# A change to a kernel

A Trainium2 kernel in raw Bass. Each change is traced through the code before it is run; then its result is given, and at the end why.

## The inputs

From the reference program:

~~~python
kernel_name = 'mk_flamingo_gated_d1_seqx_r4_667d55'
~~~

The reference program's inputs, by name, type and shape:

~~~text
x: float32 [8, 112, 256]
ctx_1024: float32 [8, 375, 256]
g_xattn: float32 [1]
g_ffn: float32 [1]
L0_xattn_Wq: float32 [256, 256]
L0_xattn_bq: float32 [256]
L0_xattn_Wk: float32 [256, 256]
L0_xattn_bk: float32 [256]
L0_xattn_Wv: float32 [256, 256]
L0_xattn_bv: float32 [256]
L0_xattn_Wo: float32 [256, 256]
L0_xattn_bo: float32 [256]
L0_ffn_gate_w: float32 [256, 8]
L0_ffn_gate_b: float32 [8]
L0_ffn_sw1: float32 [1, 256, 512]
L0_ffn_sb1: float32 [1, 512]
L0_ffn_sw2: float32 [1, 256, 256]
L0_ffn_sb2: float32 [1, 256]
L0_ffn_rw1: float32 [8, 256, 512]
L0_ffn_rb1: float32 [8, 512]
L0_ffn_rw2: float32 [8, 256, 256]
L0_ffn_rb2: float32 [8, 256]
~~~

## The kernel

This version passes the check below. Parts that the changes do not touch are left out, as marked.

~~~python
# ... lines 1 to 6 stand in the diff
ACT = mybir.ActivationFunctionType
AX = mybir.AxisListType
B, S, D = 8, 112, 256
HEADS, HD = 16, 16
KC = D // 128
TOK = B * S
HALF = TOK // 2
G = 4
NG = HEADS // G
E = 9
ER = 8
F = 256
PIECES = 3
PW = 512
# ... lines 21 to 29 stand in the diff
        def sem(name):
            return ctx.enter_context(nc.semaphore(name))
        x_sb = sb("x_sb", [S, B, D])
        w_hi = sb("w_hi", [128, E * PIECES * PW], F32R)
        w_lo = sb("w_lo", [128, E * PIECES * PW], F32R)
        ident = sb("ident", [128, 128])
        ones_r = sb("ones_r", [128, 128], F32R)
        gate_cols = sb("gate_cols", [128, 2])
        tanh_gate = sb("tanh_gate", [128, 2])
# ... lines 39 to 68 left out
        early = att.enter_context(ExitStack())
        xhat = sb("xhat", [S, B, D], scope=early)
        early.close()
# ... lines 72 to 101 stand in the diff
        sc_ps = [grid(bank[n], S, G, S) for n in (0, 1)]
        pT_ps = [grid(bank[n], S, G, S) for n in (2, 3)]
        oT_ps = grid(bank[4], 128, KC, S)
# ... lines 105 to 113 stand in the diff
        s_ctx = [sem(f"ctx_in{n}") for n in range(2)]
        s_raw = [sem(f"raw_in{j}") for j in range(PIECES)]
# ... lines 116 to 122 stand in the diff
        s_q, s_qt = sem("q_projected"), sem("qT_ready")
        s_tg = sem("tanh_gate_ready")
        s_qn = sem("q_now_ready")
        s_vp = sem("v_pad_ready")
        s_kd = [sem(f"k_diag_in{g}") for g in range(NG)]
        s_sc, s_mk, s_sh, s_ex, s_sum = (
            sem("scores_ready"), sem("scores_masked"), sem("scores_shifted"),
            sem("probs_ready"), sem("sums_ready"))
        s_pt, s_pts, s_pv = sem("probs_transposed"), sem("pT_ready"), sem("pv_done")
        s_rs, s_re, s_rt, s_rts = (
            sem("rsum_ready"), sem("rexp_ready"), sem("rsum_transposed"), sem("rT_ready"))
# ... lines 134 to 147 stand in the diff
            return slice(HD * (h % 8), HD * (h % 8) + HD)
        @block.sync
        def _(sp):
# ... lines 151 to 153 left out
            sp.dma_start(bqk_sb[:, :, :], bqk).then_inc(s_small, 16)
            sp.dma_start(bvo_sb[:, :, :], bvo.partition_broadcast(S)).then_inc(s_small, 16)
# ... lines 156 to 173 left out
            with sp.Fori(0, B // 2 - 1) as p:
                for j in range(PIECES):
                    load_weights(2 * p + 1, j)
                for g in range(NG):
                    sp.wait_ge(s_sc, NG * (2 * p + 1) + g + 1)
                    load_keys(p + 1, g)
                    if g:
                        load_weights(2 * p + 2, g - 1)
            for e in (B - 1, B):
                for j in range(PIECES):
# ... lines 184 to 199 stand in the diff
            nc.gpsimd.memset(ident[:, :], 0.0).then_inc(s_const, 1)
            nc.gpsimd.memset(mask[:, :], 0.0).then_inc(s_const, 1)
            pool.wait_ge(s_const, 2)
            nc.gpsimd.affine_select(out=ident[:, :], in_=ident[:, :], compare_op=ALU.not_equal, fill=1.0,
                                    base=0, pattern=[[-1, 128]], channel_multiplier=1).then_inc(s_const, 1)
            nc.gpsimd.affine_select(out=mask[:, :], in_=mask[:, :], compare_op=ALU.is_ge, fill=NEG,
                                    base=0, pattern=[[-1, S]], channel_multiplier=1).then_inc(s_const, 1)
            nc.gpsimd.memset(k_diag[:, :, :, :, :], 0.0).then_inc(s_zero, 1)
            nc.gpsimd.memset(v_pad[:, :, :, :, :], 0.0).then_inc(s_const, 1)
            nc.gpsimd.memset(ones_r[:, :].bitcast(F32), 1.0).then_inc(s_const, 1)
            def split(e, j):
                    at = bass.ds(PW * (PIECES * e + j), PW)
                    pool.wait_ge(s_whi, PIECES * e + j + 1)
                    nc.gpsimd.tensor_tensor(w_lo[:, at], raw[:, j, :], w_hi[:, at], ALU.subtract)\
                        .then_inc(s_wlo, 1)
            def shift(b, g):
                pool.wait_ge(s_mk, NG * b + g + 1)
# ... lines 217 to 222 stand in the diff
                    if g:
                        split(b, g - 1)
            for j in range(PIECES):
# ... lines 226 to 237 stand in the diff
                for k in range(KC):
                    last = nc.tensor.matmul(ps[:, 0:HALF], w[:, k, m * 128:(m + 1) * 128],
# ... lines 240 to 346 left out
            for n in range(2):
                for b in range(4 * n, 4 * n + 4):
                    pe.wait_ge(s_xh, B + b + 1)
                    for k in range(KC):
                        mm = nc.tensor.transpose(bank[2 * n + k][:, (b % 4) * S:(b % 4 + 1) * S],
                                                 x2n[:, b, k * 128:(k + 1) * 128], ident[0:S, 0:S])
# ... lines 353 to 411 stand in the diff
            for n in range(2):
                act.dma_start(ctxT_sb[:, :, n * HALF:(n + 1) * HALF], ctxT[:, :, n * HALF:(n + 1) * HALF])\
# ... lines 414 to 416 left out
            for n in range(2):
                for m in range(KC):
                    t = 2 * n + m
                    act.wait_ge(s_k, t + 1)
                    nc.scalar.activation(kT[:, m, n * HALF:(n + 1) * HALF], bank[t][:, 0:HALF], ACT.Identity,
                                         bias=bqk_sb[:, 1, m:m + 1]).then_inc(s_kt, 1)
# ... lines 423 to 465 left out
            def attend(i, now=True, before=True, more=True, first=False, second=False):
# ... lines 467 to 480 left out
                    act.wait_ge(s_pv, NG * i)
                if now:
# ... lines 483 to 489 stand in the diff
            with act.Fori(2, B - 1) as i:
                attend(i)
            attend(B - 1, more=False)
            attend(B, now=False, more=False)
# ... lines 494 to 527 stand in the diff
                for b in range(B):
                    if times == 0:
                        if b % (B // 2) == 0:
                            dve.wait_ge(s_x[b // (B // 2)], 16)
                        nc.vector.bn_stats(stats[:, b, :], src[:, b, :]).then_inc(s_st, 1)
# ... lines 533 to 600 left out
            dve.wait_ge(s_const, 4)
            attend(0, before=False, last=False, first=True)
            attend(1, last=False, second=True)
            with dve.Fori(2, B) as i:
                attend(i)
# ... lines 606 to 623 stand in the diff
                ins.then_inc(s_chain, 1)
# ... lines 625 to 631 stand in the diff
            step(nc.vector.tensor_reduce(gsum[:, :], pg[:, :, :], AX.X, ALU.max))
            nc.vector.tensor_tensor(pg[:, :, :], pg[:, :, :], over_e(gsum[:, :]), ALU.subtract).then_inc(s_gexp, 1)
# ... lines 634 to 637 left out
            for n in range(2):
# ... lines 639 to 643 left out
                step(nc.vector.tensor_reduce(first[:, :], eq[:, :, :], AX.X, ALU.min))
                step(nc.vector.tensor_tensor(hot[:, n, :, :], eq[:, :, :], over_e(first[:, :]), ALU.is_equal))
# ... lines 646 to 689 stand in the diff
    import concourse.bacc as bacc
    from concourse.bass_utils import run_bass_kernel_spmd
# ... lines 692 to 698 left out
    ctx = a["ctx_1024"][:, :S, :].transpose(2, 0, 1).reshape(D, TOK)
    arrays = {
# ... lines 701 to 705 left out
        "bvo": np.stack([a["L0_xattn_bv"], a["L0_xattn_bo"]]),
        "gates": np.concatenate([a["g_xattn"], a["g_ffn"]]),
# ... lines 708 to 715 stand in the diff
    out = nc.dram_tensor("out", (B, S, D), F32, kind="ExternalOutput").ap()
    block_kernel(nc, *aps, out)
    r = run_bass_kernel_spmd(nc, [{f"in_{n}": v for n, v in arrays.items()}], core_ids=[0])
    return r.results[0]["out"]
~~~

## The check

Each version is built for the chip and then run in the instruction-level simulator with its race detector on. The run must end, and the outputs must be finite and agree with the reference within bounds. A version can fail by a data race, a semaphore race, a deadlock, NaN or inf, wrong values, a read of memory that it has not written, or a refusal by the build. The simulator fills memory that was never written with NaN and refuses most reads of bytes that still belong to an earlier tile.

## Change 1, to the kernel above

~~~diff
--- before.py
+++ after.py
@@ -1,6 +1,9 @@
 from contextlib import ExitStack
 import concourse.bass as bass
 from concourse import mybir
+BF16 = mybir.dt.bfloat16
+I32 = mybir.dt.int32
+U32 = mybir.dt.uint32
 F32 = mybir.dt.float32
 F32R = mybir.dt.float32r
 ALU = mybir.AluOpType
@@ -21,9 +24,12 @@
 EPS = 1e-5
 NEG = -1e30
 LEAST = -3e38
-BIAS_ROWS = E * 2 * F // 128
-BIAS2_ROWS = E * D // 128
-def block_kernel(nc, x, ctxT, wqT, wkT, wvT, woT, bqk, bvo, gates, gate_w, gate_b, w_all, b_all, out):
+PART = 128
+TOP = 2
+NT = TOP * TOK // PART + ER - 1
+NV = 4
+def block_kernel(nc, x, ctxT, wqT, wkT, wvT, woT, bqk, bvo, gates, gate_w, gate_b, w_all, b_routed,
+                 b1_shared, b2_shared, out):
     with ExitStack() as ctx:
         def sb(name, shape, dt=F32, scope=ctx):
             return scope.enter_context(nc.sbuf_tensor(name, shape, dt))
@@ -72,30 +78,88 @@
         probs = sb("probs", [S, NG, G, S], scope=att)
         att.close()
         x2n = sb("x2n", [S, B, D])
-        x2T = sb("x2T", [128, KC, TOK])
-        x2T_hi = sb("x2T_hi", [128, KC, TOK], F32R)
-        x2T_lo = sb("x2T_lo", [128, KC, TOK], F32R)
         gw_sb = sb("gw_sb", [128, KC, ER])
         gb_sb = sb("gb_sb", [S, ER])
-        b_rows = sb("b_rows", [BIAS_ROWS + BIAS2_ROWS, 128])
-        b_rows_hi = sb("b_rows_hi", [BIAS_ROWS + BIAS2_ROWS, 128], F32R)
-        b_rows_lo = sb("b_rows_lo", [BIAS_ROWS + BIAS2_ROWS, 128], F32R)
-        bias = sb("bias", [128, E * (2 * F + D)], F32R)
+        b1s = sb("b1s", [128, 2 * KC])
+        b1s_half = sb("b1s_half", [128, KC])
+        b2s = sb("b2s", [S, D])
+        bias = sb("bias", [128, 2 * F + D], F32R)
         pg = sb("pg", [S, B, ER])
         pg2 = sb("pg2", [S, B, ER])
-        top = sb("top", [S, 2, B])
+        top = sb("top", [S, TOP, B])
         gsum = sb("gsum", [S, B])
         eq = sb("eq", [S, B, ER])
         first = sb("first", [S, B])
-        hot = sb("hot", [S, 2, B, ER])
+        hot = sb("hot", [S, TOP, B, ER])
+        both = sb("both", [S, 2 * B, ER], BF16)
         iota8 = sb("iota8", [S, B, ER])
-        cw = sb("cw", [S, B, E])
-        acc = sb("acc", [S, B, D])
-        th = sb("th", [S, 2, F])
-        ug = sb("ug", [S, 2, F])
-        gg = sb("gg", [S, 2, F])
-        gT_hi = sb("gT_hi", [128, 2, 2, S], F32R)
-        gT_lo = sb("gT_lo", [128, 2, 2, S], F32R)
+        before = sb("before", [S, S], BF16)
+        ones_b = sb("ones_b", [S, 128], BF16)
+        iota_j = sb("iota_j", [128, ER, 7])
+        less = sb("less", [128, ER, ER])
+        iota_t = sb("iota_t", [128, NT, ER])
+        iota_tok = sb("iota_tok", [S, NT])
+        iota_p = sb("iota_p", [S, PART])
+        row8 = sb("row8", [128, 1])
+        dump = sb("dump", [128, 1])
+        cnt_gt = sb("cnt_gt", [128, ER, 7])
+        tiles = sb("tiles", [128, ER])
+        t_less = sb("t_less", [128, ER, ER])
+        tile0 = sb("tile0", [128, ER])
+        tile_e = sb("tile_e", [128, NT])
+        tile_ei = sb("tile_ei", [1, NT + 1], I32)
+        e_hot = sb("e_hot", [128, NT + 1], F32R)
+        slots = sb("slots", [S, B, ER])
+        slot = sb("slot", [S, TOP * B])
+        slot_ti = sb("slot_ti", [S, TOP * B], I32)
+        slot_t = sb("slot_t", [S, TOP * B])
+        slot_p = sb("slot_p", [S, TOP * B])
+        vals = sb("vals", [S, TOP * B, NV])
+        top_hi = sb("top_hi", [S, TOP * B], F32R)
+        slot_w = sb("slot_w", [128, NT + 1])
+        late = sb("late", [128, NT])
+        empty = sb("empty", [128, NT])
+        smap = sb("smap", [128, NV, NT])
+        tok_i = sb("tok_i", [128, NT + 1], U32)
+        row_i = sb("row_i", [128, NT + 1], U32)
+        match = ctx.enter_context(ExitStack())
+        eq_t = sb("eq_t", [S, TOP * B, NT], scope=match)
+        t_ge = sb("t_ge", [128, NT, ER], scope=match)
+        match.close()
+        xg = sb("xg", [128, 2, D])
+        sel_up = sb("sel_up", [128, 2, 1], F32R)
+        sel_down = sb("sel_down", [128, 2, 1], F32R)
+        gT_hi = sb("gT_hi", [128, 2, 2, 128], F32R)
+        gT_lo = sb("gT_lo", [128, 2, 2, 128], F32R)
+        ye = sb("ye", [128, 2, D])
+        split_b = ctx.enter_context(ExitStack())
+        b_raw = sb("b_raw", [ER, 2 * F + D], scope=split_b)
+        b_hi = sb("b_hi", [ER, 2 * F + D], F32R, scope=split_b)
+        b_lo = sb("b_lo", [ER, 2 * F + D], F32R, scope=split_b)
+        slot_e = sb("slot_e", [S, TOP, B, ER], scope=split_b)
+        split_b.close()
+        xT_hi = sb("xT_hi", [128, 2, KC, 128], F32R)
+        xT_lo = sb("xT_lo", [128, 2, KC, 128], F32R)
+        th = sb("th", [128, 2, F])
+        ug = sb("ug", [128, 2, F])
+        gg = sb("gg", [128, 2, F])
+        acc = x2n
+        route = ctx.enter_context(ExitStack())
+        x2T = sb("x2T", [128, KC, TOK], scope=route)
+        x2T_hi = sb("x2T_hi", [128, KC, TOK], F32R, scope=route)
+        x2T_lo = sb("x2T_lo", [128, KC, TOK], F32R, scope=route)
+        g_sh = x2T
+        gs_hi = sb("gs_hi", [128, KC, TOK], F32R, scope=route)
+        gs_lo = sb("gs_lo", [128, KC, TOK], F32R, scope=route)
+        a_sh = sb("a_sh", [128, HALF], scope=route)
+        u_sh = sb("u_sh", [128, HALF], scope=route)
+        b_sh = sb("b_sh", [128, HALF], scope=route)
+        slot_hot = sb("slot_hot", [S, TOP * B, PART], F32R, scope=route)
+        tile_val = sb("tile_val", [S, TOP * B, NV, NT], F32R, scope=route)
+        route.close()
+        y_back = sb("y_back", [S, TOP, B, D])
+        x_rows = nc.dram_tensor("x_rows", [TOK, D], F32, kind="Internal").ap()
+        y_rows = nc.dram_tensor("y_rows", [TOP * TOK + PART, D], F32, kind="Internal").ap()
         bank = [ctx.enter_context(nc.psum_tensor(f"bank{n}", [128, 512], F32)) for n in range(8)]
         def grid(t, p, n, w):
             return t[0:p, 0:n * w].rearrange("p (n w) -> p n w", n=n)
@@ -105,9 +169,13 @@
         rT_ps = grid(bank[5], 128, KC, S)
         y_ps = bank[6][0:S, 0:D]
         h_ps = [bank[n] for n in (0, 1)]
-        gT_ps = [grid(bank[n], 128, 2, S) for n in (2, 3)]
+        xt_ps = [grid(bank[n], 128, KC, 128) for n in (2, 3)]
+        gt_ps = [grid(bank[n], 128, 2, 128) for n in (6, 7)]
         ye_ps = [bank[n] for n in (4, 5)]
         lg_ps = grid(bank[6], S, B, ER)
+        pos_ps = grid(bank[4], S, B, ER)
+        cnt_ps = bank[5][:, 0:ER]
+        map_ps = grid(bank[7], 128, NV, NT)
         s_wk, s_wv, s_wq, s_small, s_b, s_wo = (
             sem(n) for n in ("wk_in", "wv_in", "wq_in", "small_in", "biases_in", "wo_in"))
         s_x = [sem(f"x_in{n}") for n in range(2)]
@@ -116,7 +184,7 @@
         s_const, s_zero = sem("consts_ready"), sem("zeros_ready")
         s_k, s_kt = sem("k_projected"), sem("kT_ready")
         s_v, s_vs = sem("v_projected"), sem("v_ready")
-        s_st2, s_x2hi = sem("meanvars_ready"), sem("x2T_hi_ready")
+        s_st2 = sem("meanvars_ready")
         s_st, s_stats, s_std, s_rstd, s_xh = (
             sem("stats_ready"), sem("meanvar_ready"), sem("std_ready"), sem("rstd_ready"), sem("xhat_ready"))
         s_xt, s_xts = sem("xhat_transposed"), sem("xhatT_ready")
@@ -134,14 +202,29 @@
         s_on, s_y, s_yb, s_x2 = sem("oT_ready"), sem("y_projected"), sem("y_biased"), sem("x2_ready")
         s_whi, s_wlo = sem("w_hi_ready"), sem("w_lo_ready")
         s_brow, s_bias = sem("bias_rows_split"), sem("bias_in")
+        s_fc = sem("expert_consts_ready")
+        s_x2hi, s_x2t32 = sem("x2T_hi_ready"), sem("x2T_ready")
+        s_xr, s_hot, s_pos, s_cnt = sem("x_rows_stored"), sem("hot_ready"), sem("pos_ready"), sem("counts_ready")
+        s_te, s_eh = sem("tile_experts_ready"), sem("e_hot_ready")
+        s_tv, s_map, s_idx = sem("tile_val_ready"), sem("map_ready"), sem("slot_rows_ready")
+        s_us, s_tha, s_aa, s_bb, s_pu = (
+            sem("shared_up"), sem("shared_tanh"), sem("shared_a"), sem("shared_b"), sem("shared_u"))
+        s_gs, s_gsh, s_gsl, s_ys, s_yse = (
+            sem("shared_g"), sem("shared_g_hi"), sem("shared_g_lo"), sem("shared_y"), sem("shared_y_out"))
+        s_xg = [sem(f"x_gathered{n}") for n in range(2)]
+        s_yw = [sem(f"y_scattered{n}") for n in range(2)]
+        s_xtp, s_xth, s_xtl, s_sel = (
+            sem("xg_transposed"), sem("xT_hi_ready"), sem("xT_lo_ready"), sem("sel_ready"))
+        s_xs, s_rsum = sem("shared_added"), sem("routed_summed")
+        s_yback = [sem(f"y_back_in{b}") for b in range(B)]
         s_gl = sem("gate_in")
         s_chain = sem("router_step")
-        s_x2t, s_x2ts, s_x2lo = sem("x2n_transposed"), sem("x2T_ready"), sem("x2T_lo_ready")
-        s_lg, s_cw = sem("logits_ready"), sem("weights_ready")
+        s_x2t, s_x2lo = sem("x2n_transposed"), sem("x2T_lo_ready")
+        s_lg = sem("logits_ready")
         s_gexp = sem("gate_exp_ready")
-        s_h, s_th, s_ug, s_gg, s_gt, s_gth, s_gtl, s_ye, s_acc = (
+        s_h, s_th, s_ug, s_gg, s_gt, s_gth, s_gtl, s_ye, s_yo = (
             sem("h_ready"), sem("tanh_ready"), sem("u_ready"), sem("g_ready"), sem("g_transposed"),
-            sem("gT_hi_ready"), sem("gT_lo_ready"), sem("ye_ready"), sem("acc_ready"))
+            sem("gT_hi_ready"), sem("gT_lo_ready"), sem("ye_ready"), sem("ye_weighted"))
         s_fin, s_out = sem("out_ready"), sem("out_stored")
         block = ctx.enter_context(nc.Block())
         def head_rows(h):
@@ -184,16 +267,29 @@
                     load_weights(e, j)
             sp.wait_ge(s_x2, B)
             sp.wait_ge(s_wlo, PIECES * E)
-            sp.dma_start(b_rows[:, :], b_all).then_inc(s_b, 16)
             sp.dma_start(gw_sb[:, :, :], gate_w).then_inc(s_gl, 16)
             sp.dma_start(gb_sb[:, :], gate_b.partition_broadcast(S)).then_inc(s_gl, 16)
+            sp.dma_start(b_raw[:, :], b_routed).then_inc(s_b, 16)
+            sp.dma_start(b1s[:, :], b1_shared).then_inc(s_b, 16)
+            sp.dma_start(b2s[:, :], b2_shared.partition_broadcast(S)).then_inc(s_b, 16)
+            for n in range(2):
+                half = slice(n * B // 2, (n + 1) * B // 2)
+                sp.wait_ge(s_xh, B + (n + 1) * B // 2)
+                sp.dma_start(x_rows.rearrange("(b s) d -> s b d", s=S)[:, half, :], x2n[:, half, :])\
+                    .then_inc(s_xr, 16)
             sp.wait_ge(s_brow, 2)
-            sp.wait_ge(s_zero, 2)
-            sp.dma_start(bias[0:1, :].bitcast(F32), b_rows_hi[:, :].bitcast(F32)).then_inc(s_bias, 16)
-            sp.dma_start(bias[1:2, :].bitcast(F32), b_rows_lo[:, :].bitcast(F32)).then_inc(s_bias, 16)
+            sp.wait_ge(s_fc, 1)
+            sp.dma_start(bias[0:ER, :].bitcast(F32), b_hi[:, :].bitcast(F32)).then_inc(s_bias, 16)
+            sp.dma_start(bias[ER:2 * ER, :].bitcast(F32), b_lo[:, :].bitcast(F32)).then_inc(s_bias, 16)
+            for n in range(2):
+                sp.wait_ge(s_yw[n], 16 * ((NT + 1 - n) // 2))
+            for b in range(B):
+                sp.dma_start(y_back[:, :, b, :],
+                             y_rows[0:TOP * TOK, :].rearrange("(k b s) d -> s k b d", k=TOP, s=S)[:, :, b, :])\
+                    .then_inc(s_yback[b], 16)
             for b in range(B):
                 sp.wait_ge(s_fin, b + 1)
-                sp.dma_start(out[b], x2n[:, b, :]).then_inc(s_out, 16)
+                sp.dma_start(out[b], acc[:, b, :]).then_inc(s_out, 16)
             sp.wait_ge(s_out, 16 * B)
         @block.gpsimd
         def _(pool):
@@ -217,6 +313,11 @@
                 nc.gpsimd.tensor_tensor(sc_sb[:, g % 2, :, :], sc_sb[:, g % 2, :, :],
                                         rowmax[:, g % 2, :].unsqueeze(2).to_broadcast([S, G, S]), ALU.subtract)\
                     .then_inc(s_sh, 1)
+            def shared_low(t):
+                m, at = t % 2, slice(t // 2 * HALF, (t // 2 + 1) * HALF)
+                pool.wait_ge(s_gsh, t + 1)
+                nc.gpsimd.tensor_tensor(gs_lo[:, m, at], g_sh[:, m, at], gs_hi[:, m, at], ALU.subtract)\
+                    .then_inc(s_gsl, 1)
             with pool.Fori(0, B) as b:
                 for g in range(NG):
                     shift(b, g)
@@ -226,12 +327,63 @@
                 split(E - 1, j)
             pool.wait_ge(s_wlo, PIECES * E)
             pool.wait_ge(s_x2, B)
-            nc.gpsimd.memset(bias[:, :].bitcast(F32), 0.0).then_inc(s_zero, 1)
-            nc.gpsimd.iota(iota8[:, :, :], pattern=[[0, B], [1, ER]], base=0, channel_multiplier=0,
-                           allow_small_or_imprecise_dtypes=True).then_inc(s_const, 1)
-            nc.gpsimd.memset(acc[:, :, :], 0.0).then_inc(s_const, 1)
-            nc.gpsimd.memset(cw[:, :, ER:E], 1.0).then_inc(s_const, 1)
-        N_CONST_ATT, N_CONST = 6, 9
+            nc.gpsimd.memset(bias[:, :].bitcast(F32), 0.0).then_inc(s_fc, 1)
+            small = dict(allow_small_or_imprecise_dtypes=True)
+            nc.gpsimd.iota(iota8[:, :, :], pattern=[[0, B], [1, ER]], base=0, channel_multiplier=0, **small)
+            nc.gpsimd.iota(iota_j[:, :, :], pattern=[[0, ER], [PART, 7]], base=0, channel_multiplier=0, **small)
+            nc.gpsimd.iota(iota_t[:, :, :], pattern=[[1, NT], [0, ER]], base=0, channel_multiplier=0, **small)
+            nc.gpsimd.iota(iota_tok[:, :], pattern=[[1, NT]], base=0, channel_multiplier=0, **small)
+            nc.gpsimd.iota(iota_p[:, :], pattern=[[1, PART]], base=0, channel_multiplier=0, **small)
+            nc.gpsimd.iota(row8[:, :], pattern=[[0, 1]], base=0, channel_multiplier=1, **small).then_inc(s_fc, 1)
+            nc.gpsimd.iota(dump[:, :], pattern=[[0, 1]], base=-TOP * TOK, channel_multiplier=-1, **small)
+            nc.gpsimd.iota(vals[:, :, 1], pattern=[[S, TOP * B]], base=0, channel_multiplier=1, **small)
+            nc.gpsimd.memset(vals[:, :, 0], 1.0)
+            nc.gpsimd.memset(ones_b[:, :], 1.0)
+            nc.gpsimd.memset(both[:, 0:B, :], 0.0)
+            nc.gpsimd.memset(before[:, :], 1.0)
+            nc.gpsimd.memset(less[:, :, :], 1.0).then_inc(s_fc, 1)
+            pool.wait_ge(s_fc, 3)
+            nc.gpsimd.affine_select(out=before[:, :], in_=before[:, :], compare_op=ALU.is_gt, fill=0.0,
+                                    base=0, pattern=[[1, S]], channel_multiplier=-1)
+            nc.gpsimd.affine_select(out=less[:, :, :], in_=less[:, :, :], compare_op=ALU.is_gt, fill=0.0,
+                                    base=0, pattern=[[1, ER], [-1, ER]], channel_multiplier=0).then_inc(s_fc, 1)
+            for n in range(2):
+                for k in range(KC):
+                    at = slice(n * HALF, (n + 1) * HALF)
+                    pool.wait_ge(s_x2t32, 2 * n + k + 1)
+                    pool.wait_ge(s_x2hi, 2 * n + k + 1)
+                    nc.gpsimd.tensor_tensor(x2T_lo[:, k, at], x2T[:, k, at], x2T_hi[:, k, at], ALU.subtract)\
+                        .then_inc(s_x2lo, 1)
+            for n in range(2):
+                for m in range(KC):
+                    t = 2 * n + m
+                    at = slice(n * HALF, (n + 1) * HALF)
+                    pool.wait_ge(s_aa, t + 1)
+                    nc.gpsimd.tensor_tensor(u_sh[:, :], u_sh[:, :], a_sh[:, :], ALU.mult).then_inc(s_pu, 1)
+                    pool.wait_ge(s_bb, t + 1)
+                    pool.wait_ge(s_pu, t + 1)
+                    nc.gpsimd.tensor_tensor(g_sh[:, m, at], u_sh[:, :], b_sh[:, :], ALU.mult).then_inc(s_gs, 1)
+                    if t:
+                        shared_low(t - 1)
+            shared_low(3)
+            def gather(t):
+                if t >= 2:
+                    pool.wait_ge(s_xtp, t - 1)
+                nc.gpsimd.indirect_dma_start(
+                    xg[:, t % 2, :], None, x_rows, bass.IndirectOffsetOnAxis(ap=tok_i[:, t:t + 1], axis=0),
+                    bounds_check=TOK - 1).then_inc(s_xg[t % 2], 16)
+            def scatter(t):
+                pool.wait_ge(s_yo, t + 1)
+                nc.gpsimd.indirect_dma_start(
+                    y_rows, bass.IndirectOffsetOnAxis(ap=row_i[:, t:t + 1], axis=0), ye[:, t % 2, :], None,
+                    bounds_check=TOP * TOK + PART - 1).then_inc(s_yw[t % 2], 16)
+            pool.wait_ge(s_idx, 1)
+            pool.wait_ge(s_xr, 32)
+            for t in range(NT + 4):
+                if t >= 4:
+                    scatter(t - 4)
+                if t < NT:
+                    gather(t)
         @block.tensor
         def _(pe):
             def project(ps, w, rhs, m, n):
@@ -353,59 +505,123 @@
                 mm.then_inc(s_x2t, 1)
             pe.wait_ge(s_gl, 32)
             for b in range(B):
-                pe.wait_ge(s_x2ts, KC * (b // 4 + 1))
+                pe.wait_ge(s_x2t32, KC * (b // 4 + 1))
                 for k in range(KC):
                     mm = nc.tensor.matmul(lg_ps[:, b, :], x2T[:, k, b * S:(b + 1) * S], gw_sb[:, k, :],
                                           start=(k == 0), stop=(k == KC - 1))
             mm.then_inc(s_lg, 1)
-            def split_product(ps, parts_hi, parts_lo, col, width, bias_at):
-                nc.tensor.matmul(ps, ones_r[:, 0:S], bias[:, bass.ds(bias_at, width)], start=True, stop=False)
+            SHARED = (E - 1) * PIECES * PW
+            def shared_up(n):
+                for m in range(KC):
+                    for half in range(2):
+                        if n == 0:
+                            pe.wait_ge(s_x2hi, 4)
+                        else:
+                            pe.wait_ge(s_bb if half else s_aa, m + 1)
+                        for k in range(KC):
+                            at = SHARED + k * PW + half * F + m * 128
+                            terms = ((w_hi, x2T_hi), (w_hi, x2T_lo), (w_lo, x2T_hi))
+                            for i, (w, xt) in enumerate(terms):
+                                mm = nc.tensor.matmul(bank[2 * m + half][:, 0:HALF], w[:, at:at + 128],
+                                                      xt[:, k, n * HALF:(n + 1) * HALF],
+                                                      start=(k == 0 and i == 0), stop=(k == KC - 1 and i == 2))
+                        mm.then_inc(s_us, 1)
+            pe.wait_ge(s_wlo, PIECES * E)
+            pe.wait_ge(s_x2lo, 4)
+            shared_up(0)
+            pe.wait_ge(s_fc, 4)
+            pe.wait_ge(s_hot, 1)
+            nc.tensor.matmul(pos_ps, before[:, :], both[:, B:, :], start=True, stop=False)
+            for back in range(1, B):
+                mm = nc.tensor.matmul(pos_ps, ones_b[:, 0:S], both[:, B - back:2 * B - back, :],
+                                      start=False, stop=(back == B - 1))
+            mm.then_inc(s_pos, 1)
+            for b in range(B):
+                mm = nc.tensor.matmul(cnt_ps, ones_b[:, :], both[:, B + b, :], start=(b == 0), stop=(b == B - 1))
+            mm.then_inc(s_cnt, 1)
+            shared_up(1)
+            pe.wait_ge(s_tv, 2)
+            for kb in range(TOP * B):
+                mm = nc.tensor.matmul(map_ps, slot_hot[:, kb, :], tile_val[:, kb, :, :],
+                                      start=(kb == 0), stop=(kb == TOP * B - 1))
+            mm.then_inc(s_map, 1)
+            pe.wait_ge(s_te, 1)
+            for p in range(B // 2):
+                pe.wait_ge(s_gsl, 2 * (p // 2 + 1))
+                if p >= 2:
+                    pe.wait_ge(s_yse, p - 1)
+                for b in (2 * p, 2 * p + 1):
+                    ps = ye_ps[p % 2][0:S, (b % 2) * D:(b % 2 + 1) * D]
+                    t = slice(b * S, (b + 1) * S)
+                    for k in range(KC):
+                        at = SHARED + KC * PW + k * D
+                        terms = ((gs_hi, w_hi), (gs_hi, w_lo), (gs_lo, w_hi))
+                        for i, (g, w) in enumerate(terms):
+                            mm = nc.tensor.matmul(ps, g[:, k, t], w[:, at:at + D],
+                                                  start=(k == 0 and i == 0), stop=(k == KC - 1 and i == 2))
+                mm.then_inc(s_ys, 1)
+            def split_product(ps, par, sel, parts_hi, parts_lo, col, width, bias_at):
+                nc.tensor.matmul(ps, sel[:, par, :].to_broadcast([128, 128]), bias[:, bias_at:bias_at + width],
+                                 start=True, stop=False)
                 for k in range(KC):
                     rh = w_hi[:, bass.ds(col + k * width, width)]
                     rl = w_lo[:, bass.ds(col + k * width, width)]
-                    nc.tensor.matmul(ps, parts_hi[k], rh, start=False, stop=False)
-                    nc.tensor.matmul(ps, parts_hi[k], rl, start=False, stop=False)
-                    mm = nc.tensor.matmul(ps, parts_lo[k], rh, start=False, stop=(k == KC - 1))
+                    nc.tensor.matmul(ps, parts_hi[:, par, k, :], rh, start=False, stop=False)
+                    nc.tensor.matmul(ps, parts_hi[:, par, k, :], rl, start=False, stop=False)
+                    mm = nc.tensor.matmul(ps, parts_lo[:, par, k, :], rh, start=False, stop=(k == KC - 1))
                 return mm
-            def up(e, b, first):
-                if not (first and b < 2):
-                    pe.wait_ge(s_gg, B * e + b - 1)
-                t = slice(b * S, (b + 1) * S)
-                split_product(h_ps[b % 2][0:S, :], [x2T_hi[:, k, t] for k in range(KC)],
-                              [x2T_lo[:, k, t] for k in range(KC)],
-                              e * (PIECES * PW), 2 * F, e * (2 * F)).then_inc(s_h, 1)
-            def turn_g(e, b, first):
-                pe.wait_ge(s_gg, B * e + b + 1)
-                if not (first and b < 2):
-                    pe.wait_ge(s_gtl, B * e + b - 1)
+            def turn_x(t, par, first):
+                pe.wait_ge(s_xg[par], (t // 2 + 1) * 16)
+                if not first:
+                    pe.wait_ge(s_xtl, t - 1)
+                for k in range(KC):
+                    mm = nc.tensor.transpose(xt_ps[par][:, k, :], xg[:, par, k * 128:(k + 1) * 128], ident[:, :])
+                mm.then_inc(s_xtp, 1)
+            def up(t, par, col, first):
+                pe.wait_ge(s_xtl, t + 1)
+                if not first:
+                    pe.wait_ge(s_gg, t - 1)
+                split_product(h_ps[par][:, :], par, sel_up, xT_hi, xT_lo, col, 2 * F, 0).then_inc(s_h, 1)
+            def turn_g(t, par, first):
+                pe.wait_ge(s_gg, t + 1)
+                if not first:
+                    pe.wait_ge(s_gtl, t - 1)
                 for k in range(2):
-                    mm = nc.tensor.transpose(gT_ps[b % 2][:, k, :], gg[:, b % 2, k * 128:(k + 1) * 128],
-                                             ident[0:S, 0:S])
+                    mm = nc.tensor.transpose(gt_ps[par][:, k, :], gg[:, par, k * 128:(k + 1) * 128], ident[:, :])
                 mm.then_inc(s_gt, 1)
-            def down(e, b, first):
-                pe.wait_ge(s_gtl, B * e + b + 1)
-                if not (first and b < 2):
-                    pe.wait_ge(s_acc, B * e + b - 1)
-                split_product(ye_ps[b % 2][0:S, 0:D], [gT_hi[:, b % 2, k, :] for k in range(2)],
-                              [gT_lo[:, b % 2, k, :] for k in range(2)],
-                              e * (PIECES * PW) + 2 * PW, D, E * 2 * F + e * D).then_inc(s_ye, 1)
-            def expert(e, first):
-                for b in range(B):
-                    up(e, b, first)
-                    if not first or b >= 1:
-                        turn_g(*((e, b - 1) if b >= 1 else (e - 1, B - 1)), first)
-                    if not first or b >= 2:
-                        down(*((e, b - 2) if b >= 2 else (e - 1, B - 2 + b)), first)
-            pe.wait_ge(s_wlo, PIECES * E)
+            def down(t, par, col, first):
+                pe.wait_ge(s_gtl, t + 1)
+                if not first:
+                    pe.wait_ge(s_yo, t - 1)
+                split_product(ye_ps[par][:, 0:D], par, sel_down, gT_hi, gT_lo, col + 2 * PW, D, 2 * F).then_inc(s_ye, 1)
+            def column(t):
+                e = pe.value_load(tile_ei[0:1, bass.ds(t, 1)], min_val=0, max_val=ER - 1)
+                return e * (PIECES * PW)
+            def tile_step(t, par, first=False, second=False, third=False, more=True):
+                col = column(t)
+                up(t, par, col, first or second)
+                if more:
+                    turn_x(t + 1, 1 - par, first)
+                if not first:
+                    turn_g(t - 1, 1 - par, second or third)
+                if not (first or second):
+                    down(t - 2, par, column(t - 2), third)
             pe.wait_ge(s_bias, 32)
-            pe.wait_ge(s_x2lo, 4)
-            pe.wait_ge(s_const, N_CONST)
-            expert(0, True)
-            with pe.Fori(1, E) as e:
-                expert(e, False)
-            turn_g(E - 1, B - 1, False)
-            down(E - 1, B - 2, False)
-            down(E - 1, B - 1, False)
+            pe.wait_ge(s_yse, B // 2)
+            pe.wait_ge(s_te, 2)
+            pe.wait_ge(s_idx, 1)
+            turn_x(0, 0, True)
+            tile_step(0, 0, first=True)
+            tile_step(1, 1, second=True)
+            tile_step(2, 0, third=True)
+            tile_step(3, 1)
+            with pe.Fori(4, NT - 1, 2) as t:
+                tile_step(t, 0)
+                tile_step(t + 1, 1)
+            tile_step(NT - 1, 0, more=False)
+            turn_g(NT - 1, 0, False)
+            down(NT - 2, 1, column(NT - 2), False)
+            down(NT - 1, 0, column(NT - 1), False)
         @block.scalar
         def _(act):
             act.dma_start(wk_sb[:, :, :], wkT).then_inc(s_wk, 16)
@@ -483,7 +699,7 @@
                     take_values(i)
             act.wait_ge(s_qt, 2 * KC)
             act.wait_ge(s_vs, B // 2)
-            act.wait_ge(s_const, N_CONST_ATT)
+            act.wait_ge(s_const, 6)
             take_queries(0)
             attend(0, before=False, first=True)
             attend(1, second=True)
@@ -494,34 +710,80 @@
             nc.scalar.preload_act_table(ACT.Sqrt)
             act.wait_ge(s_stats, 2)
             nc.scalar.activation(std[:, :], std[:, :], ACT.Sqrt).then_inc(s_std, 1)
+            nc.scalar.preload_act_table(ACT.Exp)
             for n in range(2):
                 act.wait_ge(s_x2t, n + 1)
                 for k in range(KC):
-                    nc.scalar.activation(x2T[:, k, n * HALF:(n + 1) * HALF], bank[2 * n + k][:, 0:HALF],
-                                         ACT.Copy).then_inc(s_x2ts, 1)
+                    src, at = bank[2 * n + k][:, 0:HALF], slice(n * HALF, (n + 1) * HALF)
+                    nc.scalar.activation(x2T[:, k, at], src, ACT.Copy).then_inc(s_x2t32, 1)
+                for k in range(KC):
+                    src, at = bank[2 * n + k][:, 0:HALF], slice(n * HALF, (n + 1) * HALF)
+                    nc.scalar.activation(x2T_hi[:, k, at], src, ACT.Copy).then_inc(s_x2hi, 1)
+            act.wait_ge(s_b, 48)
+            nc.scalar.activation(b1s_half[:, :], b1s[:, 0:KC], ACT.Copy, scale=0.5).then_inc(s_tha, 1)
             act.wait_ge(s_gexp, 1)
             nc.scalar.activation(pg[:, :, :], pg[:, :, :], ACT.Exp).then_inc(s_gexp, 1)
-            def tile(e, b, skip_first, up=True, before=True):
-                if up:
-                    act.wait_ge(s_h, B * e + b + 1)
-                    if not (skip_first and b < 2):
-                        act.wait_ge(s_ug, B * e + b - 1)
-                    nc.scalar.activation(th[:, b % 2, :], h_ps[b % 2][0:S, 0:F], ACT.Tanh, scale=0.5)\
-                        .then_inc(s_th, 1)
-            def take_g(e, b, skip_first):
-                act.wait_ge(s_gt, B * e + b + 1)
-                if not (skip_first and b < 2):
-                    act.wait_ge(s_ye, B * e + b - 1)
-                nc.scalar.activation(gT_hi[:, b % 2, :, :], gT_ps[b % 2], ACT.Copy).then_inc(s_gth, 1)
-            def expert(e, first):
-                for b in range(B):
-                    tile(e, b, first)
-                    if not first or b >= 1:
-                        take_g(*((e, b - 1) if b >= 1 else (e - 1, B - 1)), first)
-            expert(0, True)
-            with act.Fori(1, E) as e:
-                expert(e, False)
-            take_g(E - 1, B - 1, False)
+            act.wait_ge(s_tha, 1)
+            for t in range(4):
+                m, at = t % 2, slice(t // 2 * HALF, (t // 2 + 1) * HALF)
+                act.wait_ge(s_us, 2 * t + 1)
+                if t:
+                    act.wait_ge(s_gs, t)
+                nc.scalar.activation(b_sh[:, :], bank[2 * m][:, 0:HALF], ACT.Tanh, bias=b1s_half[:, m:m + 1],
+                                     scale=0.5).then_inc(s_tha, 1)
+                nc.scalar.activation(a_sh[:, :], bank[2 * m][:, 0:HALF], ACT.Identity, bias=b1s_half[:, m:m + 1],
+                                     scale=0.5)
+                act.wait_ge(s_tha, t + 2)
+                nc.scalar.activation(u_sh[:, :], b_sh[:, :], ACT.Copy, bias=1.0).then_inc(s_aa, 1)
+                act.wait_ge(s_us, 2 * t + 2)
+                act.wait_ge(s_aa, t + 1)
+                nc.scalar.activation(b_sh[:, :], bank[2 * m + 1][:, 0:HALF], ACT.Identity,
+                                     bias=b1s[:, KC + m:KC + m + 1]).then_inc(s_bb, 1)
+                act.wait_ge(s_gs, t + 1)
+                nc.scalar.activation(gs_hi[:, m, at], g_sh[:, m, at], ACT.Copy).then_inc(s_gsh, 1)
+            def take_x(t, par, first):
+                act.wait_ge(s_xtp, t + 1)
+                if not first:
+                    act.wait_ge(s_h, t - 1)
+                nc.scalar.activation(xT_hi[:, par, :, :], xt_ps[par], ACT.Copy).then_inc(s_xth, 1)
+            def tanh_a(t, par, first):
+                act.wait_ge(s_h, t + 1)
+                if not first:
+                    act.wait_ge(s_ug, t - 1)
+                nc.scalar.activation(th[:, par, :], h_ps[par][:, 0:F], ACT.Tanh, scale=0.5).then_inc(s_th, 1)
+            def take_g(t, par, first):
+                act.wait_ge(s_gt, t + 1)
+                if not first:
+                    act.wait_ge(s_ye, t - 1)
+                nc.scalar.activation(gT_hi[:, par, :, :], gt_ps[par], ACT.Copy).then_inc(s_gth, 1)
+            def weigh(t, par, first):
+                act.wait_ge(s_ye, t + 1)
+                if not first:
+                    act.wait_ge(s_yw[par], (t // 2) * 16)
+                nc.scalar.activation(ye[:, par, :], ye_ps[par][:, 0:D], ACT.Copy, scale=slot_w[:, bass.ds(t, 1)])\
+                    .then_inc(s_yo, 1)
+            def tile_step(t, par, first=False, second=False, third=False, fourth=False, more=True, now=True):
+                if now:
+                    if more:
+                        take_x(t + 1, 1 - par, first)
+                    tanh_a(t, par, first or second)
+                if not first:
+                    take_g(t - 1, 1 - par, second or third)
+                if not (first or second):
+                    weigh(t - 2, par, third or fourth)
+            act.wait_ge(s_idx, 1)
+            act.wait_ge(s_bias, 32)
+            take_x(0, 0, True)
+            tile_step(0, 0, first=True)
+            tile_step(1, 1, second=True)
+            tile_step(2, 0, third=True)
+            tile_step(3, 1, fourth=True)
+            with act.Fori(4, NT - 1, 2) as t:
+                tile_step(t, 0)
+                tile_step(t + 1, 1)
+            tile_step(NT - 1, 0, more=False)
+            tile_step(NT, 1, now=False)
+            weigh(NT - 1, 0, False)
         @block.vector
         def _(dve):
             def norm(src, dst, times):
@@ -606,18 +868,10 @@
             attend(B, now=False)
             residual(B - 1)
             norm(x_sb, x2n, 1)
-            dve.wait_ge(s_b, 16)
-            nc.vector.tensor_copy(b_rows_hi[:, :], b_rows[:, :]).then_inc(s_brow, 1)
+            dve.wait_ge(s_b, 48)
+            nc.vector.tensor_copy(b_hi[:, :], b_raw[:, :]).then_inc(s_brow, 1)
             dve.wait_ge(s_brow, 1)
-            nc.vector.tensor_tensor(b_rows_lo[:, :], b_rows[:, :], b_rows_hi[:, :], ALU.subtract).then_inc(s_brow, 1)
-            for n in range(2):
-                for k in range(KC):
-                    at = slice(n * HALF, (n + 1) * HALF)
-                    dve.wait_ge(s_x2ts, 2 * n + k + 1)
-                    nc.vector.tensor_copy(x2T_hi[:, k, at], x2T[:, k, at]).then_inc(s_x2hi, 1)
-                    dve.wait_ge(s_x2hi, 2 * n + k + 1)
-                    nc.vector.tensor_tensor(x2T_lo[:, k, at], x2T[:, k, at], x2T_hi[:, k, at], ALU.subtract)\
-                        .then_inc(s_x2lo, 1)
+            nc.vector.tensor_tensor(b_lo[:, :], b_raw[:, :], b_hi[:, :], ALU.subtract).then_inc(s_brow, 1)
             steps = [0]
             def step(ins):
                 steps[0] += 1
@@ -625,7 +879,7 @@
                 dve.wait_ge(s_chain, steps[0])
             def over_e(t):
                 return t.unsqueeze(2).to_broadcast([S, B, ER])
-            dve.wait_ge(s_const, N_CONST)
+            dve.wait_ge(s_fc, 4)
             dve.wait_ge(s_gl, 32)
             dve.wait_ge(s_lg, 1)
             step(nc.vector.tensor_tensor(pg[:, :, :], lg_ps, gb_sb[:, :].unsqueeze(1).to_broadcast([S, B, ER]), ALU.add))
@@ -646,44 +900,111 @@
                 if n == 0:
                     step(nc.vector.scalar_tensor_tensor(out=pg2[:, :, :], in0=hot[:, 0, :, :], scalar=-4.0,
                                                         in1=pg[:, :, :], op0=ALU.mult, op1=ALU.add))
-            step(nc.vector.tensor_tensor(eq[:, :, :], hot[:, 0, :, :], over_e(top[:, 0, :]), ALU.mult))
-            step(nc.vector.tensor_tensor(pg2[:, :, :], hot[:, 1, :, :], over_e(top[:, 1, :]), ALU.mult))
-            step(nc.vector.tensor_tensor(cw[:, :, 0:ER], eq[:, :, :], pg2[:, :, :], ALU.add))
-            def gate(e, b, first):
-                h = h_ps[b % 2]
-                dve.wait_ge(s_th, B * e + b + 1)
-                nc.vector.scalar_tensor_tensor(out=ug[:, b % 2, :], in0=th[:, b % 2, :], scalar=1.0,
-                                               in1=h[0:S, 0:F], op0=ALU.add, op1=ALU.mult).then_inc(s_ug, 1)
-                dve.wait_ge(s_ug, B * e + b + 1)
-                if not (first and b < 2):
-                    dve.wait_ge(s_gt, B * e + b - 1)
-                nc.vector.scalar_tensor_tensor(out=gg[:, b % 2, :], in0=ug[:, b % 2, :], scalar=0.5,
-                                               in1=h[0:S, F:2 * F], op0=ALU.mult, op1=ALU.mult).then_inc(s_gg, 1)
-            def take_low(e, b):
-                dve.wait_ge(s_gth, B * e + b + 1)
-                nc.vector.tensor_tensor(gT_lo[:, b % 2, :, :], gT_ps[b % 2], gT_hi[:, b % 2, :, :], ALU.subtract)\
+            dve.wait_ge(s_fc, 4)
+            nc.vector.tensor_tensor(both[:, B:, :], hot[:, 0, :, :], hot[:, 1, :, :], ALU.add).then_inc(s_hot, 1)
+            KB = TOP * B
+            top16 = top[:, :, :].rearrange("p k b -> p (k b)")
+            step(nc.vector.tensor_copy(top_hi[:, :], top16))
+            nc.vector.tensor_copy(vals[:, :, 2], top_hi[:, :].bitcast(F32))
+            nc.vector.tensor_tensor(vals[:, :, 3], top16, top_hi[:, :].bitcast(F32), ALU.subtract)
+            step(nc.vector.tensor_scalar(late[:, 0:1], row8[:, :], ER - 0.5, -float(ER), ALU.is_ge, ALU.mult))
+            step(nc.vector.tensor_tensor(row8[:, :], row8[:, :], late[:, 0:1], ALU.add))
+            dve.wait_ge(s_cnt, 1)
+            step(nc.vector.tensor_tensor(cnt_gt[:, :, :], iota_j[:, :, :],
+                                         cnt_ps.unsqueeze(2).to_broadcast([128, ER, 7]), ALU.is_lt))
+            step(nc.vector.tensor_reduce(tiles[:, :], cnt_gt[:, :, :], AX.X, ALU.add))
+            step(nc.vector.tensor_tensor(t_less[:, :, :], less[:, :, :],
+                                         tiles[:, :].unsqueeze(1).to_broadcast([128, ER, ER]), ALU.mult))
+            step(nc.vector.tensor_reduce(tile0[:, :], t_less[:, :, :], AX.X, ALU.add))
+            dve.wait_ge(s_pos, 1)
+            step(nc.vector.scalar_tensor_tensor(out=slots[:, :, :],
+                                                in0=tile0[0:S, :].unsqueeze(1).to_broadcast([S, B, ER]),
+                                                scalar=float(PART), in1=pos_ps, op0=ALU.mult, op1=ALU.add))
+            for k in range(TOP):
+                last = nc.vector.tensor_tensor(slot_e[:, k, :, :], hot[:, k, :, :], slots[:, :, :], ALU.mult)
+            step(last)
+            step(nc.vector.tensor_reduce(slot[:, :], slot_e[:, :, :, :].rearrange("p k b e -> p (k b) e"), AX.X, ALU.add))
+            step(nc.vector.tensor_scalar(slot_ti[:, :], slot[:, :], PART / 2 - 0.5, 1.0 / PART, ALU.subtract, ALU.mult))
+            step(nc.vector.tensor_copy(slot_t[:, :], slot_ti[:, :]))
+            step(nc.vector.scalar_tensor_tensor(out=slot_p[:, :], in0=slot_t[:, :], scalar=-float(PART),
+                                                in1=slot[:, :], op0=ALU.mult, op1=ALU.add))
+            step(nc.vector.tensor_tensor(eq_t[:, :, :], iota_tok[:, :].unsqueeze(1).to_broadcast([S, KB, NT]),
+                                         slot_t[:, :].unsqueeze(2).to_broadcast([S, KB, NT]), ALU.is_equal))
+            nc.vector.tensor_tensor(tile_val[:, :, :, :], eq_t[:, :, :].unsqueeze(2).to_broadcast([S, KB, NV, NT]),
+                                    vals[:, :, :].unsqueeze(3).to_broadcast([S, KB, NV, NT]), ALU.mult).then_inc(s_tv, 1)
+            nc.vector.tensor_tensor(slot_hot[:, :, :], iota_p[:, :].unsqueeze(1).to_broadcast([S, KB, PART]),
+                                    slot_p[:, :].unsqueeze(2).to_broadcast([S, KB, PART]), ALU.is_equal).then_inc(s_tv, 1)
+            step(nc.vector.tensor_tensor(t_ge[:, :, :], iota_t[:, :, :],
+                                         tile0[:, :].unsqueeze(1).to_broadcast([128, NT, ER]), ALU.is_ge))
+            step(nc.vector.tensor_reduce(tile_e[:, :], t_ge[:, :, :], AX.X, ALU.add))
+            step(nc.vector.tensor_scalar(tile_e[:, :], tile_e[:, :], -1.0, None, ALU.add))
+            nc.vector.tensor_copy(tile_ei[0:1, 0:NT], tile_e[0:1, :]).then_inc(s_te, 1)
+            nc.vector.tensor_scalar(e_hot[:, 0:NT], tile_e[:, :], row8[:, 0:1], None, ALU.is_equal).then_inc(s_te, 1)
+            dve.wait_ge(s_map, 1)
+            step(nc.vector.tensor_copy(smap[:, :, :], map_ps))
+            nc.vector.tensor_tensor(slot_w[:, 0:NT], smap[:, 2, :], smap[:, 3, :], ALU.add)
+            nc.vector.tensor_scalar(late[:, :], smap[:, 1, :], TOK - 0.5, -float(TOK), ALU.is_ge, ALU.mult)
+            step(nc.vector.tensor_scalar(empty[:, :], smap[:, 0, :], 1.0, dump[:, 0:1], ALU.subtract, ALU.mult))
+            nc.vector.tensor_tensor(tok_i[:, 0:NT], late[:, :], smap[:, 1, :], ALU.add)
+            nc.vector.tensor_tensor(row_i[:, 0:NT], empty[:, :], smap[:, 1, :], ALU.add).then_inc(s_idx, 1)
+            dve.wait_ge(s_xr, 32)
+            for p in range(B // 2):
+                dve.wait_ge(s_ys, p + 1)
+                nc.vector.tensor_tensor(acc[:, 2 * p:2 * p + 2, :], grid(ye_ps[p % 2], S, 2, D),
+                                        b2s[:, :].unsqueeze(1).to_broadcast([S, 2, D]), ALU.add).then_inc(s_yse, 1)
+            def add_shared(b):
+                dve.wait_ge(s_yse, b // 2 + 1)
+                nc.vector.scalar_tensor_tensor(out=x_sb[:, b, :], in0=acc[:, b, :], scalar=tanh_gate[0:S, 1:2],
+                                               in1=x_sb[:, b, :], op0=ALU.mult, op1=ALU.add).then_inc(s_xs, 1)
+            def take_x(t, par, first):
+                if not first:
+                    dve.wait_ge(s_h, t - 1)
+                nc.vector.tensor_copy(sel_up[:, par, :], e_hot[:, bass.ds(t, 1)]).then_inc(s_sel, 1)
+                dve.wait_ge(s_xth, t + 1)
+                nc.vector.tensor_tensor(xT_lo[:, par, :, :], xt_ps[par], xT_hi[:, par, :, :], ALU.subtract)\
+                    .then_inc(s_xtl, 1)
+            def gate(t, par, first):
+                dve.wait_ge(s_th, t + 1)
+                nc.vector.scalar_tensor_tensor(out=ug[:, par, :], in0=th[:, par, :], scalar=1.0,
+                                               in1=h_ps[par][:, 0:F], op0=ALU.add, op1=ALU.mult).then_inc(s_ug, 1)
+                dve.wait_ge(s_ug, t + 1)
+                if not first:
+                    dve.wait_ge(s_gt, t - 1)
+                nc.vector.scalar_tensor_tensor(out=gg[:, par, :], in0=ug[:, par, :], scalar=0.5,
+                                               in1=h_ps[par][:, F:2 * F], op0=ALU.mult, op1=ALU.mult).then_inc(s_gg, 1)
+            def take_g(t, par, first=False):
+                if not first:
+                    dve.wait_ge(s_ye, t - 1)
+                nc.vector.tensor_copy(sel_down[:, par, :], e_hot[:, bass.ds(t, 1)]).then_inc(s_sel, 1)
+                dve.wait_ge(s_gth, t + 1)
+                nc.vector.tensor_tensor(gT_lo[:, par, :, :], gt_ps[par], gT_hi[:, par, :, :], ALU.subtract)\
                     .then_inc(s_gtl, 1)
-            def collect(e, b):
-                dve.wait_ge(s_ye, B * e + b + 1)
-                nc.vector.scalar_tensor_tensor(out=acc[:, b, :], in0=ye_ps[b % 2][0:S, 0:D],
-                                               scalar=cw[:, b, bass.ds(e, 1)], in1=acc[:, b, :],
-                                               op0=ALU.mult, op1=ALU.add).then_inc(s_acc, 1)
-            def expert(e, first):
-                for b in range(B):
-                    gate(e, b, first)
-                    if not first or b >= 1:
-                        take_low(*((e, b - 1) if b >= 1 else (e - 1, B - 1)))
-                    if not first or b >= 2:
-                        collect(*((e, b - 2) if b >= 2 else (e - 1, B - 2 + b)))
-            expert(0, True)
-            with dve.Fori(1, E) as e:
-                expert(e, False)
-            take_low(E - 1, B - 1)
-            collect(E - 1, B - 2)
-            collect(E - 1, B - 1)
-            dve.wait_ge(s_acc, B * E)
+            def tile_step(t, par, first=False, second=False, third=False, more=True):
+                if more:
+                    take_x(t + 1, 1 - par, first)
+                gate(t, par, first or second)
+                if not first:
+                    take_g(t - 1, 1 - par, second or third)
+            dve.wait_ge(s_bias, 32)
+            take_x(0, 0, True)
+            tile_step(0, 0, first=True)
+            tile_step(1, 1, second=True)
             for b in range(B):
-                nc.vector.scalar_tensor_tensor(out=x2n[:, b, :], in0=acc[:, b, :], scalar=tanh_gate[0:S, 1:2],
+                add_shared(b)
+            tile_step(2, 0, third=True)
+            tile_step(3, 1)
+            with dve.Fori(4, NT - 1, 2) as t:
+                tile_step(t, 0)
+                tile_step(t + 1, 1)
+            tile_step(NT - 1, 0, more=False)
+            take_g(NT - 1, 0)
+            dve.wait_ge(s_xs, B)
+            for b in range(B):
+                dve.wait_ge(s_yback[b], 16)
+                nc.vector.tensor_tensor(acc[:, b, :], y_back[:, 0, b, :], y_back[:, 1, b, :], ALU.add)\
+                    .then_inc(s_rsum, 1)
+                dve.wait_ge(s_rsum, b + 1)
+                nc.vector.scalar_tensor_tensor(out=acc[:, b, :], in0=acc[:, b, :], scalar=tanh_gate[0:S, 1:2],
                                                in1=x_sb[:, b, :], op0=ALU.mult, op1=ALU.add).then_inc(s_fin, 1)
 def kernel(**inputs):
     import numpy as np
@@ -708,8 +1029,9 @@
         "gate_w": rows(a["L0_ffn_gate_w"]),
         "gate_b": a["L0_ffn_gate_b"],
         "w_all": np.ascontiguousarray(np.concatenate([w1, w2], axis=1).reshape(E * PIECES, 128, PW)),
-        "b_all": np.concatenate([a["L0_ffn_rb1"].ravel(), a["L0_ffn_sb1"].ravel(),
-                                 a["L0_ffn_rb2"].ravel(), a["L0_ffn_sb2"].ravel()]).reshape(-1, 128),
+        "b_routed": np.ascontiguousarray(np.concatenate([a["L0_ffn_rb1"], a["L0_ffn_rb2"]], axis=1)),
+        "b1_shared": np.ascontiguousarray(a["L0_ffn_sb1"].reshape(2 * KC, 128).T),
+        "b2_shared": a["L0_ffn_sb2"].reshape(D),
     }
     nc = bacc.Bacc("TRN2", target_bir_lowering=False, num_devices=1)
     aps = [nc.dram_tensor(f"in_{n}", v.shape, F32, kind="ExternalInput").ap() for n, v in arrays.items()]
~~~

### Trace

1. Hunks, in order.
- Constants: PART=128, TOP=2, NT=14+7=21, NV=4.
- Buffers: the bias rows, `cw` and the old `acc` go. Routing tables and tile buffers come, with scopes `match`, `split_b` and `route`, `acc = x2n`, `g_sh = x2T`, and DRAM `x_rows`/`y_rows`.
- PSUM: xt on banks 2,3; gt on 6,7; pos on 4; cnt on 5; map on 7.
- Semaphores: about forty new names.
- Sync: loads `b_raw`, `b1s`, `b2s`, stores `x_rows`, fetches `y_back`.
- Pool: constants, low parts, shared products, gathers and scatters.
- PE, Activation, Vector: a dense shared expert and 21 routed tiles.
- Host: bias arrays reshaped.

2. Space. Printed tensors before `att`: x_sb 8192, w_hi and w_lo 55296 each, ident and ones_r 512 each, gates 16, giving 119824. After `att.close()`: x2n 8192, gw/gb 96, b1s to bias 4120, pg to iota8 1920, `before` to `row_i` 4640, xg/sel/gT/ye 8208. The xT/th/ug/gg group is 10240, larger than `split_b` at 9728. `route` is 5·7168 + 3·1792 + 8192 + 5376 = 54784. Lines 39 to 68 may hold permanent statistics buffers and are left out, so the total cannot be closed. This stays a risk.

3. Do overlays get overwritten early? xg lies on `eq_t`/`t_ge`; gathers wait `s_idx`, which Vector raises after its last reads of both. xT_hi lies on `b_raw`; Activation waits `s_idx` and `s_bias` 32. y_back lies on x2T and x2T_hi; sync waits `s_yw` 176 and 160, which follow every down product, hence `s_yse` and all of the shared work. All closed.

4. Does `g_sh = x2T` destroy live data? Readers of x2T are the logits and Pool's `x2T_lo`. Pool's first g_sh write waits `s_aa` 1, after `s_us` 1, which PE raises after the logits and after its wait for `s_x2lo` 4, so after the whole `x2T_lo` loop. `shared_up(1)` reads only hi and lo. Closed.

5. Does `acc = x2n` race the stores? PE's transposes of x2n precede the map matmul, and Vector has waited `s_map`. It also has `dve.wait_ge(s_xr, 32)` before the first acc write. The last loop overwrites acc after `s_xs` B.

6. Shared expert, t=0: tanh raises `s_tha` to 2, and the copy waits t+2=2. b_sh is rewritten only after `s_aa` 1, that is, after its reader. Pool multiplies after `s_aa` and `s_bb`. At t=1 tanh waits `s_gs` 1, so Pool has left a_sh, u_sh and b_sh. For n=1, bank 2m waits `s_aa` m+1 and bank 2m+1 waits `s_bb` m+1, each raised after that bank's first reading. The gating is (tanh(a/2)+1)·a/2·b, correct with the halved bias.

7. Routing. `before` keeps m-p>0; column b of `both[:, B-back:2*B-back]` is batch b-back, or the zero part. Position therefore counts all earlier tokens. Tiles per expert count 128j<cnt for j=0..6, covering 896. The total is at most floor((1792+8·127)/128)=21. An expert with no tile is skipped because the last e with tile0≤t wins. Slot 127 gives 0.496 and slot 128 gives 0.504 before the int32 write. That needs rounding to nearest, and the Trainium skill does not say how that conversion rounds.

8. Map: value 1 is kb·112+p, at most 1791, so token = value minus 896 where k=1. An empty slot gives (0-1)·(-(1792+p)) = 1792+p, within the bound 1919. Its token is 0 and its weight 0, so finite work lands in dump rows. Row8 folds partitions 8 to 15 onto 0 to 7; the others exceed 7, and their bias rows are zero by memset. All constants used here are behind `s_fc` 4.

9. PSUM reuse. PE writes ye_ps (4,5) for the shared down products after `s_te` 1, by which Vector has read cnt and pos. xt_ps 2,3 and h_ps 0,1 follow `s_yse` 4. gt_ps[1] on bank 7 follows `s_idx`, after smap was copied. In `ye_ps` two groups share a bank, but one ends before the other starts.

10. Routed pipeline, first trips. Step 0: up(0), turn_x(1). Step 1: up(1), turn_x(2) waits `s_xtl` 1, turn_g(0). Step 2: down(0). Step 3: down(1) waits `s_yo` 0, trivially true. weigh(0) and weigh(1) skip the scatter wait; weigh(2) waits `s_yw[0]` 16. Pool issues scatter(0) after gather(3), which needs `s_xtp` 2 from step 0. No cycle.

11. Middle trip, t=10. up(10) needs `s_xtl` 11, from Vector's take_x in step 9, and `s_gg` 9. turn_x(11) needs gather(11), behind scatter(7), which needs `s_yo` 8 from weigh(7) in step 9 after down(7) there. Vector take_g(9) waits `s_ye` 8, again down(7). Forward progress holds. The sel columns precede xT_lo or gT_lo on Vector, so `s_xtl` and `s_gtl` cover them.

12. Last trips: Fori takes 4..18 in pairs, through 19; step 20 follows, then turn_g(20), down(19), down(20). Activation's step 21 takes g(20) and weighs 19, then 20. Even scatters number 11, odd 10, matching sync's waits. Each `s_yw` and `s_xg` has one DMA in flight, so no partial count can mislead a wait.

13. Do scatters conflict in DRAM? Real rows are unique. Dump row 1792+p can be written by scatters of neighbouring tiles, t and t+1, on different semaphores; two DMAs on one queue are not ordered. Only padding collides, and `y_rows[0:TOP * TOK, :]` never reads it. Whether the detector charges the rows named by `row_i`, or the whole tensor, is not shown.

14. Operands: Pool touches only SBUF and DRAM; stationary `sel` with step 0 has one partition row step; Vector takes one PSUM input each time. `tile_ei` is read at 0..20, all written, after `s_te` 2. Host order matches the new parameters.

15. Forecast: no printed line yields a certain fault. The riskiest new access is the scatter into the shared dump rows, harmless to values because y_back reads below row 1792. The remaining doubts are that overlap in the detector, the narrow space and how the int32 write rounds. A pass is expected.

Verdict before the run: it passes the check (chance of passing: 69 in 100).

### Result

The version failed with a data race.

~~~text
RaceCondition: Single-core race (core 0)
WRITE(y_rows) without proper synchronization with prior op WRITE(y_rows) that updates y_scattered1 to 144, but this WRITE only waited on y_scattered1 >= 128. Both are SDMA packets (numbered per (queue, engine) ring, over the whole run, in the order their producers registered them): prior is packet #38 on SWDGE queue 0 (qPoolDynamic) engine 0; current is packet #39 on SWDGE queue 0 (qPoolDynamic) engine 0: same ring (engine 0), but no packet from #38 up to (not including) #39 carries DMB or WB, and a bit on the later packet itself orders nothing before it. Remedy: DMB or WB on the earlier packe [cut]
Prior Instruction I-631 :  PL DMACopy out=[dt.float32@y_rows_set:[[256, 1920], [1, 256]]] in=[dt.float32@ye_set+256:[[512, 128], [1, 256]], dt.uint32@row_i_set+17:[[22, 128], [1, 1]], R[Pool_val_1919_629]] queue=qPoolDynamic mode=Copy oob_is_err=True cce_op=AluOpType.bypass single_packet=False ant_dge_precooked=False  update:S[y_scattered1]+=16
Current Instruction I-635 :  PL DMACopy out=[dt.float32@y_rows_set:[[256, 1920], [1, 256]]] in=[dt.float32@ye_set:[[512, 128], [1, 256]], dt.uint32@row_i_set+18:[[22, 128], [1, 1]], R[Pool_val_1919_633]] queue=qPoolDynamic mode=Copy oob_is_err=True cce_op=AluOpType.bypass single_packet=False ant_dge_precooked=False  update:S[y_scattered0]+=16
~~~

## Trying a fix

Step 13 found this: the prior write is `scatter(17)`, ninth odd tile, raising `y_scattered1` to 144; the current one is `scatter(18)`, ordered only after 128, the eighth. Each scatter must wait for its predecessor's full count. The remedy text is cut.

~~~diff
--- before.py
+++ after.py
@@ -375,4 +375,6 @@
             def scatter(t):
                 pool.wait_ge(s_yo, t + 1)
+                if t:
+                    pool.wait_ge(s_yw[1 - t % 2], 16 * ((t + 1) // 2))
                 nc.gpsimd.indirect_dma_start(
                     y_rows, bass.IndirectOffsetOnAxis(ap=row_i[:, t:t + 1], axis=0), ye[:, t % 2, :], None,
~~~

`scatter(18)` now waits for 144 and `scatter(20)` for 160, so every pair of neighbours is ordered, and by chaining all scatters. The awaited DMA is already issued, so no cycle arises; its semaphore's next increment comes from a later scatter, after the wait. No bytes are added. The remaining risk is a hidden fault in the tail, such as `y_back`, or in the numerical result. Chance of passing: 88 in 100.

The patched version passed the check.

The pass confirms that ordering neighbouring scatters satisfies the check; the patched version was not run on a chip. Step 13 found the shared dump rows; that the pair is tiles 17 and 18 comes from the message. The wait cures the fault but orders more than needed: among scatters 18 to 20 it also holds one whose rows differ from its predecessor's. "Each scatter must wait" is false: up to `scatter(17)` the predecessor is already ordered through a gather, as the hindsight shows. Separate padding rows per tile would also remove the overlap, but they need more rows in `y_rows` and a larger `bounds_check` besides another `dump`.

## Why change 1 failed

Two DMA writes to the same bytes must be ordered, for instance by a wait on the first one's full count; the Trainium skill's page on DMA says that sharing a queue or engine does not order them. Before the change Vector summed expert outputs in `acc`, with no scatter. On a chip (not run) the overlap would spoil only padding rows, since `y_back` reads `y_rows[0:TOP * TOK, :]`; only the checker objects.

The trace in hindsight. The forecast of a pass was wrong. Step 13 reached the exact overlap, and noted the two semaphores and the unordered queue. It then let the missing reader decide. The check fails a version on an unordered pair of writes to the same rows, read or not, so the value argument could not close it.

The step left open whether the detector works by row or by tensor, yet either can lead to a race here. The late first report does not decide it. Up to tile 17, `weigh(t)` comes after `take_x(t + 3)` on Activation, and so after the full count of `gather(t + 3)`, which Pool issues after `scatter(t - 1)`. The Trainium skill's page on DMA says that an increment lands only after every earlier write of its engine, so that count covers `scatter(t - 1)` too. `scatter(18)` is the first with no such gather, since step 20 runs with `more=False`. NT = 21 is a worst-case tile count, so when the counts need 19 tiles or fewer, at least the last two are wholly empty and share all 128 dump rows. For scatters 18 to 20, `pool.wait_ge(s_yo, t + 1)` and weigh's wait on its own parity do not cover the preceding scatter; the patched version waits for it directly.

Step 3 also miscounts: `y_back` is 2·8·256·4 = 16384 bytes, so it covers `x2T`, `x2T_hi` and 2048 bytes of `x2T_lo`. Its waits still come after those readers.

To carry over. When padding slots of an indirect scatter go to shared dump rows, check that scatters in flight together have distinct rows or a wait between them. That nobody reads the rows protects the values, but does not satisfy this race check.
